# A change to a kernel

A Trainium2 kernel in raw Bass. Each change is traced through the code before it is run; then its result is given, and at the end why.

## The inputs

From the reference program:

~~~python
kernel_name = 'mk_pixart_resid_d2_seqx_r8_7837e1'
~~~

The reference program's inputs, by name, type and shape:

~~~text
x: float32 [16, 128, 128]
cond_1024: float32 [16, 128]
ctx_1024: float32 [16, 77, 128]
L0_xcond_attn1_wq: float32 [128, 1024]
L0_xcond_attn1_wk: float32 [128, 1024]
L0_xcond_attn1_wv: float32 [128, 1024]
L0_xcond_attn1_wo: float32 [1024, 128]
L0_xcond_attn1_bo: float32 [128]
L0_xcond_attn2_wq: float32 [128, 1024]
L0_xcond_attn2_wk: float32 [128, 1024]
L0_xcond_attn2_wv: float32 [128, 1024]
L0_xcond_attn2_wo: float32 [1024, 128]
L0_xcond_attn2_bo: float32 [128]
L0_xcond_ff_w1: float32 [128, 1024]
L0_xcond_ff_b1: float32 [1024]
L0_xcond_ff_w2: float32 [512, 128]
L0_xcond_ff_b2: float32 [128]
L0_xcond_norm1_w: float32 [128, 256]
L0_xcond_norm1_b: float32 [256]
L0_xcond_norm2_w: float32 [128, 256]
L0_xcond_norm2_b: float32 [256]
L0_xcond_norm3_w: float32 [128, 256]
L0_xcond_norm3_b: float32 [256]
L0_ffn_sg: float32 [352, 128]
L0_ffn_su: float32 [352, 128]
L0_ffn_sd: float32 [128, 352]
L0_ffn_rg: float32 [7, 352, 128]
L0_ffn_ru: float32 [7, 352, 128]
L0_ffn_rd: float32 [7, 128, 352]
L0_ffn_wr: float32 [7, 128]
L0_ffn_rb: float32 [7]
L1_xcond_q_mu: float32 [1, 1, 128]
L1_xcond_q_logsig: float32 [1, 1, 128]
L1_xcond_lnkv_g: float32 [128]
L1_xcond_lnkv_b: float32 [128]
L1_xcond_lnq_g: float32 [128]
L1_xcond_lnq_b: float32 [128]
L1_xcond_lnm_g: float32 [128]
L1_xcond_lnm_b: float32 [128]
L1_xcond_lnp_g: float32 [128]
L1_xcond_lnp_b: float32 [128]
L1_xcond_wk: float32 [128, 128]
L1_xcond_bk: float32 [128]
L1_xcond_wv: float32 [128, 128]
L1_xcond_bv: float32 [128]
L1_xcond_wq: float32 [128, 128]
L1_xcond_bq: float32 [128]
L1_xcond_wu: float32 [128, 128]
L1_xcond_bu: float32 [128]
L1_xcond_w1: float32 [128, 128]
L1_xcond_b1: float32 [128]
L1_xcond_w2: float32 [128, 128]
L1_xcond_b2: float32 [128]
L1_ffn_w_gate: float32 [128, 8]
L1_ffn_b_gate: float32 [8]
L1_ffn_W1: float32 [8, 128, 512]
L1_ffn_b1: float32 [8, 512]
L1_ffn_W2: float32 [8, 512, 128]
L1_ffn_b2: float32 [8, 128]
~~~

## The kernel

This version passes the check below. Parts that the changes do not touch are left out, as marked.

~~~python
from contextlib import ExitStack
import concourse.bass as bass
from concourse import mybir
F32 = mybir.dt.float32
I32 = mybir.dt.int32
ALU = mybir.AluOpType
ACT = mybir.ActivationFunctionType
X = mybir.AxisListType.X
P = 128
B = 16
D = 128
C = 77
H = 16
DH = 64
# ... lines 15 to 19 left out
TOK = B * P
EA, IA = 7, 352
CA = -(-IA // P)
EB, FB = 8, 512
NR = (2 * TOK + EA * (P - 1)) // P
NB = (TOK + EB * (P - 1)) // P
SLOT_ITERS = 3
ROW = D + 2
NSLOT = 4
# ... lines 29 to 47 left out
NBANK = 3
RSQRT_STEPS = 11
LN_STEPS = 3
FIRST_LOOPED = 3
def streams(i):
    return {s for s, b in (("A", i), ("B", i - 1), ("C", i - 2), ("N", i + 1)) if 0 <= b < B}
def proj_plan():
    full, done, last, plan = 0, {"act": 0, "dve": 0}, [None] * NBANK, {}
# ... lines 56 to 79 left out
def from_one(eng, sem, count):
    if not isinstance(count, int) or count >= 1:
        eng.wait_ge(sem, count)
# ... lines 83 to 94 left out
def program(nc, A, row_names, out):
    PLAN = proj_plan()
    with ExitStack() as ctx:
        def sb(name, *shape, dt=F32):
            return ctx.enter_context(nc.sbuf_tensor("sb_" + name, list(shape), dt))
# ... lines 100 to 102 left out
        def sem(name):
            return ctx.enter_context(nc.semaphore(name))
# ... lines 105 to 111 left out
        x_sb = sb("x", P, B, D)
# ... lines 113 to 121 left out
        mv_all = sb("mv_all", P, B, 2)
        rsq_all = sb("rsq_all", P, 3, B)
        rstd_all = sb("rstd_all", P, B)
# ... lines 125 to 158 left out
        w2b = sb("w2b", P, EB, FB // P, D)
        spent = gate_up[:, :, :].rearrange("p e n -> p (e n)")
        b1b = spent[:, 0:EB * FB].rearrange("p (e n) -> p e n", e=EB)
        b2b = spent[:, EB * FB:EB * (FB + D)].rearrange("p (e n) -> p e n", e=EB)
        S = sb("S", P, B, D)
        s_rest = sb("s_rest", P, B, D)
        zs = z_all
# ... lines 166 to 177 stand in the diff
        sh_act = hid[:, 0:4 * CA, :].rearrange("p (c b) t -> p c (b t)", c=CA)
        sh_h = [t[:, 0:4 * CA, :].rearrange("p (c b) t -> p c (b t)", c=CA) for t in (S, s_rest)]
        sent = [t.rearrange("p (b d) -> p b d", b=B) for t in (sb("sent", P, B * ROW)[:, :], att_or_sent[:, :])]
        blk_x = sb("blk_x", P, NSLOT, ROW)
        meta = sb("meta", P, NR, 2)
        dest = sb("dest", P, NSLOT, dt=I32)
        blk_xT = sb("blk_xT", P, 2, P)
# ... lines 185 to 190 stand in the diff
        slot1, slot2 = (sb(n, P, B, dt=I32) for n in ("slot1", "slot2"))
        cnt, nblk, cblk, base = (sb(n, P, EB) for n in ("cnt", "nblk", "cblk", "base"))
        bge = sb("bge", 1, NR, EB)
        bex = sb("bex", 1, NR)
        lgmax, nmax, esum, rsum, rcol, nbias = (sb(n, P, B) for n in ("lgmax", "nmax", "esum", "rsum", "rcol", "nbias"))
        rows_a = nc.dram_tensor("rows_a", (NR * P, ROW), F32, kind="Internal").ap()
        rows_b = nc.dram_tensor("rows_b", (NB * P, ROW), F32, kind="Internal").ap()
        back_a = nc.dram_tensor("back_a", (2 * TOK + NR * P, D), F32, kind="Internal").ap()
        back_b = nc.dram_tensor("back_b", (TOK + NB * P, D), F32, kind="Internal").ap()
        wq, wk, wv = ([watt[:, a, j, :] for a in range(2)] for j in range(3))
        wo = [watt[:, a, 3, :].rearrange("p (c n) -> p c n", c=NCH) for a in range(2)]
        R = {}
        at_col = 0
        for name, n in row_names:
            R[name] = rows[:, at_col:at_col + n]
            at_col += n
        wks, wvs, wqTs, wus, w1s, w2s = (slot_w[:, n, :] for n in range(6))
        lnkv_g, lnkv_b, lnq_g, lnq_b, lnm_g, lnm_b, bk, bq, sb1_, bv = (cols[:, 14 + n:15 + n] for n in range(10))
        bank = [ctx.enter_context(nc.psum_tensor(f"bank{n}", [P, 512], F32)) for n in range(8)]
        proj = bank[0:NBANK]
        def quads(t):
            return t[:, :].rearrange("p (h n) -> p h n", h=QH)
# ... lines 213 to 218 left out
        pre_dve = sem("pre_dve")
# ... lines 220 to 231 left out
        ln_step, ln_root = ({s: sem(n + s) for s in ("B", "CA")} for n in ("ln_step", "ln_root"))
# ... lines 233 to 236 left out
        ld_moe, ld_slot, ld_cond, ld_moe_b, zeroed, consts_ready = (
            sem(n) for n in ("ld_moe", "ld_slot", "ld_cond", "ld_moe_b", "zeroed", "consts_ready"))
        pre_slot_full, pre_slot_done = sem("pre_slot_full"), sem("pre_slot_done")
        ctx_step, ctx_rsqrt = sem("ctx_step"), sem("ctx_rsqrt")
        rt_step = {x: sem("rt_step_" + x) for x in "ab"}
# ... lines 242 to 248 stand in the diff
            sem("sh_" + n) for n in ("T_done", "T_ready", "up_done", "act_done", "h_ready", "y_done", "added"))
        xT_done, xT_ready, up_done, act_done, h_ready, hT_done, hT_ready, y_done, y_ready = (
            {x: sem(n + x) for x in "ab"} for n in (
                "xT_done_", "xT_ready_", "up_done_", "act_done_", "h_ready_", "hT_done_", "hT_ready_", "y_done_", "y_ready_"))
        came_back = [sem(f"came_back{g}") for g in range(4)]
        x2_step = sem("x2_step")
# ... lines 255 to 271 stand in the diff
        G = 4
        LANES = ((0, 1), (2, 3))
        def tiles(lane):
            return range(4 * LANES[lane][0], 4 * LANES[lane][-1] + 4)
        NBLK = {"a": NR, "b": NB}
        RANK_BANK = {"a": 7, "b": 2}
        def first_phase_over(eng):
            eng.wait_ge(emptied["dve"], PLAN[B + 1, "logit"][2])
# ... lines 280 to 286 stand in the diff
            def load_x(first, last, sem_):
                sp.dma_start(x_sb[:, first:last, :], A["x"][first:last].rearrange("b s d -> s b d")).then_inc(sem_, 16)
# ... lines 289 to 312 left out
            for t, n, pad in ((rows_a, NR, A["pad_a"]), (rows_b, NB, A["pad_b"])):
                sp.dma_start(t[:, 0:D].rearrange("(n p) d -> p n d", p=P),
                             zeros[:, :].unsqueeze(1).broadcast_to([P, n, D])).then_inc(zeroed, 16)
                sp.dma_start(t[:, D:], pad).then_inc(zeroed, 16)
# ... lines 317 to 326 stand in the diff
                    load(x, src, m, m)
                with sp.Fori(1, rounds) as q:
                    for u in range(NSLOT):
                        load(x, src, NSLOT * q + u, u)
                for m in range(NSLOT * rounds, NBLK[x]):
                    load(x, src, m, m % NSLOT)
                for u in range(NSLOT):
                    sp.wait_ge(returned[x][u], 16 * len(range(u, NBLK[x], NSLOT)))
            sp.wait_ge(scattered["a"], 16 * 2 * B)
# ... lines 336 to 341 left out
            sp.dma_start(spent[:, 0:EB * (FB + D)], A["b12"].partition_broadcast(P)).then_inc(ld_moe_b, 16)
            sp.wait_ge(scattered["b"], 16 * B)
# ... lines 344 to 347 left out
            for g in range(G):
                sp.wait_ge(out_ready, g + 1)
                sp.dma_start(out[4 * g:4 * g + 4].rearrange("b s d -> s b d"),
                             x_sb[:, 4 * g:4 * g + 4, :]).then_inc(out_sem, 16)
            sp.wait_ge(out_sem, 16 * G)
        @block.tensor
        def _(pe):
# ... lines 355 to 369 left out
            pe.wait_ge(pre_dve, PRE_Z1)
            turns(0, 1)
            def use(i, name):
                bank, _, _, free = PLAN[FIRST_LOOPED if not isinstance(i, int) else i, name]
# ... lines 374 to 386 left out
            def turn(i, name, src):
                pe.transpose(use(i, name)[:, 0:P], src[:, :], eye[:, :]).then_inc(proj_full, 1)
# ... lines 389 to 500 left out
            def rank_sums(x, n_exp):
                pe.wait_ge(hot_ready[x], 1)
                pe.wait_ge(ld_moe, 48)
                src = hot[:, 0:n_exp, :].rearrange("p e t -> p (e t)")
# ... lines 505 to 515 left out
            pe.wait_ge(pre_dve, PRE_ALL)
# ... lines 517 to 533 left out
            for g in range(G):
# ... lines 535 to 538 left out
                mm.then_inc(pre_slot_full, 1)
            for stage, (w, src, rowsn) in enumerate(((wks, xinT, P), (wvs, xinT, P), (wqTs, kkT, P))):
                for g in range(G):
                    t = slot_bank()
                    pe.wait_ge(pre_slot_done, (g + 1) if src is xinT else G + g + 1)
                    pe.matmul(t[0:rowsn, 0:4 * C], w, flat(src, g), start=True, stop=True).then_inc(pre_slot_full, 1)
# ... lines 545 to 547 left out
            pe.wait_ge(pre_slot_done, 2 * G)
            for b in range(B):
                mm = pe.matmul(t[0:C, b:b + 1], kkT[:, b, :], bq, start=True, stop=True)
            mm.then_inc(pre_slot_full, 1)
            for g in range(G):
                t = slot_bank()
                pe.wait_ge(pre_slot_done, 2 * G + g + 1)
                for n in range(4):
                    mm = pe.matmul(t[0:C, n * D:(n + 1) * D], vT[:, 4 * g + n, :], wus, start=True, stop=True)
                mm.then_inc(pre_slot_full, 1)
            pe.wait_ge(ld_moe, 48)
            pe.wait_ge(pre_slot_done, 5 * G + 1)
# ... lines 560 to 574 left out
            for g in range(G):
                pe.wait_ge(sh_T_ready, g + 1)
                for c in range(CA):
# ... lines 578 to 583 left out
                    mm.then_inc(sh_up_done, 1)
                    if c == 0 and g >= 1:
                        sh_down(g - 1)
# ... lines 587 to 598 stand in the diff
            def step_a(q, u):
                n, v, here = NSLOT * q + u, 1 - u % 2, u % 2
                if exists(n + 1, NR):
                    e_up = expert_of(expert_a, n + 1, EA)
                if exists(n - 1, NR):
                    e_down = expert_of(expert_a, n - 1, EA)
                if exists(n + 1, NR):
# ... lines 606 to 620 left out
                if exists(n - 1, NR):
                    if is_iteration(n, NR):
                        pe.wait_ge(hT_ready["a"], NR)
# ... lines 624 to 631 left out
            def turn_group(g, ready, count, done, src=zs):
                pe.wait_ge(ready, count)
# ... lines 634 to 636 left out
            def slot_logits(it, lane):
                for g in LANES[lane]:
                    turn_group(g, zq_ready, it * G + g + 1, zqT_done)
                for g in LANES[lane]:
                    pe.wait_ge(zqT_ready, it * G + g + 1)
                    for n in range(4):
                        b = 4 * g + n
                        mm = pe.matmul(quads(bank[2 * g + 1])[0:C, n, :], kq[:, b, :], zsT[:, b, :], start=True, stop=True)
# ... lines 645 to 655 stand in the diff
                    if g == LANES[0][1]:
                        turn_group(g, normed_by_dve, it + 1, zmT_done)
                    else:
                        turn_group(g, zm_ready, it * (G - 1) + max(g, 1), zmT_done)
                for g in LANES[lane]:
                    pe.wait_ge(zmT_ready, it * G + g + 1)
                    pe.matmul(bank[2 * g + 1][:, :], w1s, flat(zsT, g), start=True, stop=True).then_inc(hid_done, 1)
            def slot_mlp(it, lane):
                for g in LANES[lane]:
                    pe.wait_ge(hid_ready, it * G + g + 1)
                    for n in range(4):
# ... lines 667 to 673 stand in the diff
                slot_hidden(it, 0)
                slot_update(it, 1)
                slot_mlp(it, 0)
                slot_hidden(it, 1)
                slot_mlp(it, 1)
            for lane in range(2):
                for g in LANES[lane]:
# ... lines 681 to 720 left out
        def _(act):
# ... lines 722 to 733 left out
            act.wait_ge(pre_dve, PRE_ADA)
            turned(0, 1)
            def empty(i, name, dst, src=None, **kw):
                bank = PLAN[FIRST_LOOPED if not isinstance(i, int) else i, name][0]
                act.wait_ge(proj_full, at(i, lambda j: PLAN[j, name][1]))
                act.activation(dst, src(proj[bank]), kw.pop("f", ACT.Copy), **kw).then_inc(emptied["act"], 1)
# ... lines 740 to 761 left out
            def iteration(i, S):
                unit = units(S)
                for k in range(N_STEPS):
# ... lines 765 to 770 left out
                    if unit(k - 2):
                        s, _, u = unit(k - 2)
                        n = P if s == "A" else C
                        act.wait_ge(T_done, at(i, lambda t: units_before(t) + u + 1))
                        act.activation(probT[0:n, u % 2, :, :], trans[u % 2][0:n, :, :], ACT.Copy).then_inc(probT_ready, 1)
                    if unit(k):
                        s, _, u = unit(k)
                        n = P if s == "A" else C
                        act.wait_ge(sub_done, at(i, lambda t: units_before(t) + u + 1))
                        act.activation(expd[:, u % 2, :, 0:n], shifted[:, u % 2, :, 0:n], ACT.Exp,
                                       scale=DH ** -0.5).then_inc(exp_done, 1)
# ... lines 782 to 784 left out
                    if unit(k - 2) and unit(k - 2)[1] % 2:
                        s, j, u = unit(k - 2)
                        act.wait_ge(pv_done, at(i, lambda t: (units_before(t) + u + 1) // 2))
                        act.activation(oT[s][:, 4 * (j // 2):4 * (j // 2) + 4, :], pvo[:, :, :], ACT.Copy).then_inc(o_kept, 1)
# ... lines 789 to 800 left out
            def from_slot_bank(dst, view, f=ACT.Copy, **kw):
                t = bank[seen[0] % 7]
                seen[0] += 1
                act.wait_ge(pre_slot_full, seen[0])
                act.activation(dst, view(t), f, **kw).then_inc(pre_slot_done, 1)
# ... lines 806 to 813 left out
            act.activation(wgt2[:, :], top2[:, :], ACT.Exp).then_inc(exp_out["a"], 1)
# ... lines 815 to 821 left out
            def sh_turned(g):
                act.wait_ge(sh_T_done, g + 1)
                act.activation(group_of(zsT, g), bank[0][:, :], ACT.Copy).then_inc(sh_T_ready, 1)
            sh_turned(0)
            for g in range(G):
                for c in range(CA):
                    w = min(P, IA - c * P)
                    act.wait_ge(sh_up_done, CA * g + c + 1)
                    from_one(act, sh_h_ready, CA * (g - 1) + c + 1)
# ... lines 831 to 836 stand in the diff
                    act.wait_ge(xT_done[x], m + 1)
                    act.activation(blk_xT[:, u % 2, :], bank[0][:, 0:P], ACT.Copy).then_inc(xT_ready[x], 1)
            def step_a(q, u):
                n, v, here = NSLOT * q + u, 1 - u % 2, u % 2
                turned_rows("a", q, u, NR)
                if exists(n + 1, NR):
                    act.wait_ge(up_done["a"], n + 2)
                    act.activation(blk_act[:, v, 0:IA], bank[1 + v][:, 0:IA], ACT.Silu).then_inc(act_done["a"], 1)
                if exists(n, NR):
# ... lines 846 to 849 left out
                    act.activation(blk_hT[0:IA - full * P, here, full, :], bank[5][0:IA - full * P, full * P:(full + 1) * P],
                                   ACT.Copy).then_inc(hT_ready["a"], 1)
            skewed(act, NR, step_a)
            act.wait_ge(ld_slot, 48)
            act.activation(es_b[:, :], R["q_logsig"], ACT.Exp).then_inc(exp_out["a"], 1)
            def modulated_group(g, done, count, ready, scale, bias):
                act.wait_ge(done, count)
                act.activation(group_of(zsT, g), bank[2 * g][:, :], ACT.Identity, scale=scale, bias=bias).then_inc(ready, 1)
            def normed(lane, stat, count, ready, src=S, dst=zs, groups=2):
                act.wait_ge(stat, count)
                for b in tiles(lane)[:4 * groups]:
                    ins = act.activation(dst[:, b, 0:D], src[:, b, :], ACT.Identity, scale=rstd_all[:, b:b + 1],
                                         bias=nbias[:, b:b + 1])
                    if b % 4 == 3:
                        ins.then_inc(ready, 1)
            def slot_queries(it, lane):
                normed(lane, statq_ready, it * 2 + lane + 1, zq_ready)
                for g in LANES[lane]:
                    modulated_group(g, zqT_done, it * G + g + 1, zqT_ready, lnq_g, lnq_b)
            def slot_exps(it, lane):
                act.wait_ge(nmax_ready, it * 2 + lane + 1)
# ... lines 871 to 877 stand in the diff
                for g in LANES[lane]:
                    modulated_group(g, zmT_done, it * G + g + 1, zmT_ready, lnm_g, lnm_b)
            def slot_gelu(it, lane):
# ... lines 881 to 887 stand in the diff
                normed(0, statm_ready, it * 2 + 1, zm_ready, groups=1)
                slot_turned(it, 0)
                slot_exps(it, 1)
# ... lines 891 to 897 stand in the diff
                    act.wait_ge(z3T_done, g + 1)
                    act.activation(group_of(zsT, g), bank[2 * g][:, :], ACT.Copy).then_inc(z3T_ready, 1)
            act.wait_ge(exp_in["b"], 1)
            act.activation(hot1[:, :, :].rearrange("p e t -> p t e"), hot2[:, :, :].rearrange("p e t -> p t e"),
                           ACT.Exp).then_inc(exp_out["b"], 1)
            def step_b(q, u):
                n, v, here = NSLOT * q + u, 1 - u % 2, u % 2
# ... lines 905 to 911 left out
        def _(dve):
            count, roots = [0], [0]
            def step(ins):
                count[0] += 1
                ins.then_inc(pre_dve, 1)
            def settle():
                dve.wait_ge(pre_dve, count[0])
# ... lines 919 to 1015 left out
            def normed_parts(key, b, parts):
                dve.wait_ge(ln_root[key], b + 1)
                stand()
                for n, src, dst, ready in parts:
                    dve.tensor_scalar(dst[:, :], src, mv[:, n, 0:1], rstd[:, n:n + 1],
                                      ALU.subtract, ALU.mult).then_inc(ready, 1)
            def residual(i, name, dst, rest):
                filled(i, name)
                dve.tensor_tensor(dst, bank_of(i, name)[:, 0:D], rest, ALU.add).then_inc(emptied["dve"], 1)
# ... lines 1025 to 1027 left out
            def softmax_in(i, s, u):
# ... lines 1029 to 1031 left out
                dve.tensor_reduce(smax[:, u % 2, :], s_in, X, ALU.max).then_inc(max_done, 1)
                dve.wait_ge(max_done, at(i, lambda t: units_before(t) + u + 1))
                dve.tensor_tensor(shifted[:, u % 2, :, 0:n], s_in, smax[:, u % 2, :].unsqueeze(2).broadcast_to([P, QH, n]),
                                  ALU.subtract).then_inc(sub_done, 1)
            def softmax_sums(i, s, u):
                n = P if s == "A" else C
                dve.wait_ge(exp_done, at(i, lambda t: units_before(t) + u + 1))
                dve.tensor_reduce(row_sum[:, u % 2, :], expd[:, u % 2, :, 0:n], X, ALU.add).then_inc(row_sum_done, 1)
# ... lines 1040 to 1042 left out
                dve.reciprocal(rden[:, u % 2, :], row_sum[:, u % 2, :]).then_inc(rden_done, 1)
            def iteration(i, S):
                unit = units(S)
                c = i - 2
                for k in range(N_STEPS):
# ... lines 1048 to 1064 left out
                    if k == AT["glu"] and "C" in S:
                        filled(i, "lin")
                        dve.wait_ge(gelu_done, c + 1)
                        for n in range(FF // P):
                            ins = dve.scalar_tensor_tensor(glu[:, n, :], bank_of(i, "lin")[:, n * P:(n + 1) * P],
# ... lines 1070 to 1082 left out
                            parts = [(0, tile(x_sb, c), zC, z_ready["C"])] + parts
# ... lines 1084 to 1098 left out
            def routing(x, n_exp, picks, table, n_blk):
                done, at_step = rt_step[x], [0]
                def link(ins):
                    at_step[0] += 1
                    ins.then_inc(done, 1)
                    dve.wait_ge(done, at_step[0])
# ... lines 1105 to 1150 left out
                if picks == 2:
                    dve.wait_ge(exp_out[x], 1)
# ... lines 1153 to 1157 left out
                link(dve.tensor_tensor(bge[0:1, 0:n_blk, 0:n_exp], R["blocks"][0:1, 0:n_blk].unsqueeze(2).broadcast_to([1, n_blk, n_exp]),
                                       cblk[0:1, 0:n_exp].unsqueeze(1).broadcast_to([1, n_blk, n_exp]), ALU.is_ge))
                link(dve.tensor_reduce(bex[0:1, 0:n_blk], bge[0:1, 0:n_blk, 0:n_exp], X, ALU.add))
                link(dve.tensor_scalar(table[0:1, :], bex[0:1, 0:n_blk], float(n_exp - 1), None, ALU.min))
                dve.sem_inc(table_ready[x], 1)
                if picks == 1:
                    dve.wait_ge(exp_out[x], 1)
                    link(dve.tensor_reduce(top1[:, :], by_t(hot1), X, ALU.add))
# ... lines 1166 to 1172 stand in the diff
                dve.wait_ge(sh_y_done, g + 1)
                dve.tensor_tensor(group(x_sb, g), group(x_sb, g), quads(bank[7])[:, :, :], ALU.add).then_inc(sh_added, 1)
            for g in range(G):
                from_one(dve, sh_y_done, g - 1)
                for c in range(CA):
                    w = min(P, IA - c * P)
                    dve.wait_ge(sh_act_done, CA * g + c + 1)
                    dve.tensor_tensor(sh_h[g % 2][0:w, c, :], bank[1 + CA + c][0:w, :], sh_act[0:w, c, :],
                                      ALU.mult).then_inc(sh_h_ready, 1)
# ... lines 1182 to 1184 left out
            def step_a(q, u):
                n, v, here = NSLOT * q + u, 1 - u % 2, u % 2
                if exists(n + 1, NR):
                    dve.wait_ge(act_done["a"], n + 2)
                    dve.tensor_tensor(blk_h[:, v, 0:IA], bank[3 + v][:, 0:IA], blk_act[:, v, 0:IA],
                                      ALU.mult).then_inc(h_ready["a"], 1)
# ... lines 1191 to 1193 left out
            def leave(x, q, u, t, other, op):
# ... lines 1195 to 1197 left out
                if op == ALU.mult:
                    dve.tensor_scalar(blk_y[:, r, :], t[:, 0:D], other, None, op).then_inc(y_ready[x], 1)
                else:
                    dve.tensor_tensor(blk_y[:, r, :], t[:, 0:D], other, op).then_inc(y_ready[x], 1)
            skewed(dve, NR, step_a)
            class Count:
                def __init__(self, links, roots):
                    self.links0, self.roots0, self.links, self.roots = links, roots, 0, 0
            def link(at_, ins):
                at_.links += 1
                ins.then_inc(sl_step, 1)
                dve.wait_ge(sl_step, at_.links0 + at_.links)
            def measured(at_, lane, src):
                last = tiles(lane)[-1]
# ... lines 1212 to 1223 left out
            def deviations(at_, lane, meanwhile=()):
                c = slice(tiles(lane)[0], tiles(lane)[-1] + 1)
                at_.roots += 1
                dve.tensor_scalar(rsq_all[:, 0, c], mv_all[:, c, 1], EPS, None, ALU.add).then_inc(sl_var, 1)
                for _ in meanwhile:
                    pass
                dve.wait_ge(sl_root, at_.roots0 + at_.roots)
                stand()
            def statistics(at_, lane, src, stat, meanwhile=()):
                for _ in measured(at_, lane, src):
                    pass
# ... lines 1235 to 1252 stand in the diff
                dve.wait_ge(S_ready, last_of(it, lane))
                statistics(at_, lane, S, statq_ready, meanwhile)
            def maxima(at_, it, lane):
                c = slice(tiles(lane)[0], tiles(lane)[-1] + 1)
                for g in LANES[lane]:
                    dve.wait_ge(lg_done, it * G + g + 1)
                    ins = dve.tensor_reduce(lgmax[0:C, 4 * g:4 * g + 4], quads(bank[2 * g + 1])[0:C, :, :], X, ALU.max)
# ... lines 1260 to 1275 stand in the diff
                    for j in range(2):
                        ins = dve.reciprocal(rcol[:, 4 * g + 2 * j:4 * g + 2 * j + 2],
                                             bank[2 * g + j][:, D:2 * (D + 1):D + 1])
                    link(at_, ins)
                    dve.wait_ge(S_rest, it * G + g + 1)
                    for n in range(4):
                        b = 4 * g + n
                        ins = dve.scalar_tensor_tensor(S[:, b, :], bank[2 * g + n // 2][:, (n % 2) * (D + 1):(n % 2) * (D + 1) + D],
                                                       rcol[:, b:b + 1], s_rest[:, b, :], ALU.mult, ALU.add)
                    ins.then_inc(mid_ready, 1)
            def mlp_in(at_, it, lane, meanwhile=()):
                dve.wait_ge(mid_ready, last_of(it, lane))
# ... lines 1288 to 1293 left out
            def mlp_sums(at_, it, lane):
                for g in LANES[lane]:
                    dve.wait_ge(mlp_done, it * G + g + 1)
                    dve.wait_ge(mid_rest, it * G + g + 1)
                    dve.tensor_tensor(group(S, g), quads(bank[2 * g])[:, :, :], group(s_rest, g), ALU.add).then_inc(sum_ready, 1)
# ... lines 1299 to 1330 stand in the diff
            dve.wait_ge(exp_out["a"], 2)
            def x2_sums(lane):
                if lane == 0:
                    for k in range(2):
                        for g in LANES[lane]:
                            dve.wait_ge(came_back[g], 16)
                            dve.tensor_tensor(group(x_sb, g), group(x_sb, g), picked[:, 4 * g:4 * g + 4, k, :],
                                              ALU.add).then_inc(x2_step, 1)
                        dve.wait_ge(x2_step, 2 * k + 2)
                else:
                    dve.wait_ge(x2_by_pool, 4)
# ... lines 1342 to 1361 stand in the diff
            def step_b(q, u):
                n, v, here = NSLOT * q + u, 1 - u % 2, u % 2
                if exists(n + 1, NB):
                    dve.wait_ge(up_done["b"], n + 2)
                    e = expert_of(n + 1)
                    dve.tensor_tensor(blk_h[:, v, :], bank[1 + v][:, :], b1b[:, bass.ds(e, 1), :].rearrange("p a n -> p (a n)"),
# ... lines 1368 to 1373 left out
            for g in range(G):
                dve.wait_ge(came_back[g], 32)
                for b in range(4 * g, 4 * g + 4):
                    ins = dve.scalar_tensor_tensor(x_sb[:, b, :], picked[:, b, 0, :], wgt1[:, b:b + 1], x_sb[:, b, :],
# ... lines 1378 to 1380 left out
        def _(pool):
# ... lines 1382 to 1391 left out
            def iteration(i, S):
# ... lines 1393 to 1398 left out
                if "B" in S:
# ... lines 1400 to 1403 left out
                    pool.tensor_copy(ctxcur[:, :], ctxT[:, bass.ds((i - 1) * C, C)]).then_inc(ctxcur_ready, 1)
                unit = units(S)
                for k in range(N_STEPS):
                    if unit(k - 1):
                        s, _, u = unit(k - 1)
# ... lines 1409 to 1411 left out
                        pool.tensor_tensor(e, e, rden[:, u % 2, :].unsqueeze(2).broadcast_to([P, QH, n]),
                                           ALU.mult).then_inc(norm_done, 1)
# ... lines 1414 to 1417 left out
                    if "C" in S and k == AT["wo2"] + 1:
                        pool.wait_ge(emptied["dve"], at(i, lambda j: PLAN[j, "wo2"][2]))
                        pool.tensor_tensor(xbx[:, :], xb[:, :], tile(x_sb, i - 2), ALU.add).then_inc(xbx_ready, 1)
                if "A" in S:
                    pool.wait_ge(emptied["dve"], at(i, lambda j: PLAN[j, "wo1"][2]))
                    pool.tensor_tensor(tile(x0b, i), xa[:, :], R["bo2"], ALU.add).then_inc(xab_ready, 1)
# ... lines 1424 to 1431 left out
            pool.wait_ge(pre_dve, PRE_Z1)
            add_row(x0b, 0, FIRST_TILES, "bo1").then_inc(rows_added, 1)
            iteration(0, streams(0))
            pool.wait_ge(pre_dve, PRE_ALL)
            add_row(x0b, FIRST_TILES, B, "bo1").then_inc(rows_added, 1)
            add_row(x_sb, 0, B, "ffb2").then_inc(rows_added, 1)
# ... lines 1438 to 1444 left out
            def scatter(x, picks, dst):
                pool.wait_ge(zeroed, 64)
                pool.wait_ge(routed[x], 1)
                for b in range(B):
                    for k, slots in enumerate(picks):
                        pool.indirect_dma_start(dst, bass.IndirectOffsetOnAxis(ap=slots[:, b:b + 1], axis=0),
                                                sent[k][:, b, 0:ROW], None).then_inc(scattered[x], 16)
            def stand():
                pool.sem_inc(fence_pool, 1)
            def send_back(x, dst):
                def step(q, u):
# ... lines 1456 to 1462 stand in the diff
                    m, r = n - 1, (u - 1) % NSLOT
                    if exists(m, NBLK[x]):
                        pool.wait_ge(meta_kept[x], m + 1)
                        from_one(pool, returned[x][r], 16 * (q - (u == 0)))
                        stand()
                        pool.tensor_copy(dest[:, r:r + 1], meta[:, bass.ds(m, 1), 0:1].rearrange("p a n -> p (a n)")).then_inc(
                            dest_ready[x], 1)
                        pool.wait_ge(dest_ready[x], m + 1)
                        pool.wait_ge(y_ready[x], m + 1)
                        stand()
                        pool.indirect_dma_start(dst, bass.IndirectOffsetOnAxis(ap=dest[:, r:r + 1], axis=0),
                                                blk_y[:, r, :], None).then_inc(returned[x][r], 16)
# ... lines 1475 to 1477 left out
            for k in range(2):
                pool.tensor_copy(sent[k][:, :, 0:D], z_all[:, :, :]).then_inc(sent_ready, 1)
                pool.tensor_copy(sent[k][:, :, D], tok_ids[:, k, :]).then_inc(sent_ready, 1)
            pool.wait_ge(sent_ready, 4)
            scatter("a", (slot1, slot2), rows_a)
# ... lines 1483 to 1493 stand in the diff
                    pool.tensor_tensor(group(x_sb, g), group(x_sb, g), picked[:, 4 * g:4 * g + 4, k, :],
                                       ALU.add).then_inc(x2_by_pool, 1)
                pool.wait_ge(x2_by_pool, 2 * k + 2)
            def root(n, lane):
# ... lines 1498 to 1508 stand in the diff
                    pool.tensor_tensor(group(s_rest, g), group(S, g), group(cb2, g), ALU.add).then_inc(mid_rest, 1)
# ... lines 1510 to 1538 stand in the diff
            send_back("b", back_b)
def layout(I):
    import numpy as np
# ... lines 1542 to 1587 left out
~~~

## The check

Each version is built for the chip and then run in the instruction-level simulator with its race detector on. The run must end, and the outputs must be finite and agree with the reference within bounds. A version can fail by a data race, a semaphore race, a deadlock, NaN or inf, wrong values, a read of memory that it has not written, or a refusal by the build. The simulator fills memory that was never written with NaN and refuses most reads of bytes that still belong to an earlier tile.

## Change 1, to the kernel above

~~~diff
--- before.py
+++ after.py
@@ -166,12 +166,15 @@
         zsT = sb("zsT", P, B, P)
         hid = sb("hid", P, B, P)
         att_or_sent = sb("att_or_sent", P, B * ROW)
-        att = att_or_sent[0:C, 0:B * P].rearrange("c (b t) -> c b t", b=B)
+        att = att_or_sent[0:C + 1, 0:B * P].rearrange("c (b t) -> c b t", b=B)
         cb2 = sb("cb2", P, B, D)
         kq = sb("kq", P, B, C)
         kqb = sb("kqb", C, B)
         vu = sb("vu", C, B, D + 1)
         es_b = sb("es_b", P, D)
+        vus = sb("vus", C + 1, B, D + 1)
+        vsumT = sb("vsumT", P, B)
+        vsum = sb("vsum", B, D + 1)
         picked = sb("picked", P, B, 2, D)
         xinT, kkT, vT = (picked[:, 5 * n:5 * n + 5, :, :].rearrange("p b k d -> p (b k d)")[:, 0:B * C].rearrange(
             "p (b c) -> p b c", b=B) for n in range(3))
@@ -185,6 +188,7 @@
         blk_act, blk_h = (hid[:, 8 * n:8 * n + 8, :].rearrange("p (u c) t -> p u (c t)", u=2) for n in range(2))
         blk_hT = zsT[:, 0:8, :].rearrange("p (u c) t -> p u c t", u=2)
         blk_y = sb("blk_y", P, NSLOT, D)
+        rest_b, rest_mu = blk_y[:, 0, :], blk_y[:, 1, :]
         hot1, hot2, hot, run, slot, rt = (sb(n, P, EB, B) for n in ("hot1", "hot2", "hot", "run", "slot", "rt"))
         top1, top2, idx, wgt1, wgt2, slot1f, slot2f = (
             sb(n, P, B) for n in ("top1", "top2", "idx", "wgt1", "wgt2", "slot1f", "slot2f"))
@@ -242,7 +246,10 @@
         hot_ready, rank_done, exp_in, exp_out, routed, table_ready, scattered = (
             {x: sem(n + x) for x in "ab"} for n in (
                 "hot_ready_", "rank_done_", "exp_in_", "exp_out_", "routed_", "table_ready_", "scattered_"))
-        blk_in, returned = ({x: [sem(f"{n}_{x}{u}") for u in range(NSLOT)] for x in "ab"} for n in ("blk_in", "returned"))
+        blk_in = [sem(f"blk_in{u}") for u in range(NSLOT)]
+        returned = {x: [sem(f"returned_{x}{u}") for u in range(NSLOT)] for x in "ab"}
+        def blocks_in(x, r, count):
+            return 16 * (count + (len(range(r, NR, NSLOT)) if x == "b" else 0))
         meta_kept, dest_ready = ({x: sem(n + x) for x in "ab"} for n in ("meta_kept_", "dest_ready_"))
         sent_ready = sem("sent_ready")
         sh_T_done, sh_T_ready, sh_up_done, sh_act_done, sh_h_ready, sh_y_done, sh_added = (
@@ -255,17 +262,17 @@
         sl_step, sl_var, sl_root = sem("sl_step"), sem("sl_var"), sem("sl_root")
         statq_ready, statm_ready, stat3_ready = (
             sem("sl_" + n) for n in ("statq_ready", "statm_ready", "stat3_ready"))
-        zqT_done, zqT_ready, lg_done, nmax_ready, att_exp, att_ready, upd_done, mid_ready, mid_rest = (
+        zqT_done, zqT_ready, lg_done, nmax_ready, att_exp, rsum_ready, vus_ready, upd_done, mid_ready, mid_rest = (
             sem("sl_" + n) for n in ("zqT_done", "zqT_ready", "lg_done", "nmax_ready", "att_exp",
-                                     "att_ready", "upd_done", "mid_ready", "mid_rest"))
+                                     "rsum_ready", "vus_ready", "upd_done", "mid_ready", "mid_rest"))
         zmT_done, zmT_ready, hid_done, hid_ready, mlp_done, sum_ready, S_ready, S_rest = (
             sem("sl_" + n) for n in ("zmT_done", "zmT_ready", "hid_done", "hid_ready", "mlp_done",
                                      "sum_ready", "S_ready", "S_rest"))
         zq_ready, zm_ready, z3_ready = (sem(n + "_ready") for n in ("sl_zq", "sl_zm", "z3"))
         normed_by_dve = sem("normed_by_dve")
+        stats_ready, zs_ready, zg_ready = (sem("sl_" + n) for n in ("stats_ready", "zs_ready", "zg_ready"))
         x3_ready, z3T_done, z3T_ready, lgb_done = (
             sem(n) for n in ("x3_ready", "z3T_done", "z3T_ready", "lgb_done"))
-        fin_step = sem("fin_step")
         x2_by_pool = sem("x2_by_pool")
         fence, fence_pool = sem("fence"), sem("fence_pool")
         out_ready = sem("out_ready")
@@ -280,7 +287,7 @@
             eng.wait_ge(z_kept, B + 1)
         N_SMALL = 4
         FIRST_TILES = 4
-        PRE_Z1, PRE_ADA, PRE_ALL = 6, 7, 13
+        PRE_Z1, PRE_ADA, PRE_ALL, PRE_VSUM = 6, 7, 13, 14
         block = ctx.enter_context(nc.Block())
         @block.sync
         def _(sp):
@@ -317,10 +324,12 @@
             first_phase_over(sp)
             sp.dma_start(cb2[:, :, :].rearrange("p b d -> p (b d)"),
                          A["cond"].rearrange("b d -> (b d)").partition_broadcast(P)).then_inc(ld_cond, 16)
+            sp.wait_ge(pre_slot_done, 5 * G + 2)
+            sp.dma_start(vus[C:C + 1, :, :], vsum[:, :].unsqueeze(0)).then_inc(ld_cond, 16)
             def load(x, src, m, u):
                 from_one(sp, xT_done[x], m - NSLOT + 1)
                 from_one(sp, meta_kept[x], m - NSLOT + 1)
-                sp.dma_start(blk_x[:, u, 0:ROW], src[bass.ds(m * P, P), 0:ROW]).then_inc(blk_in[x][u], 16)
+                sp.dma_start(blk_x[:, u, 0:ROW], src[bass.ds(m * P, P), 0:ROW]).then_inc(blk_in[u], 16)
             def load_blocks(x, src):
                 rounds = NBLK[x] // NSLOT
                 for m in range(NSLOT):
@@ -587,12 +596,15 @@
                     if c == 1 and g + 1 < G:
                         sh_turn(g + 1)
             sh_down(G - 1)
+            pe.wait_ge(pre_dve, PRE_VSUM)
+            pe.matmul(bank[1][0:B, 0:D], vsumT[:, :], wus, start=True, stop=True).then_inc(pre_slot_full, 1)
             pe.wait_ge(sh_added, G)
+            pe.wait_ge(pre_slot_done, 5 * G + 2)
             pe.wait_ge(table_ready["a"], 1)
             def turn_rows(x, q, u):
                 m, r = NSLOT * q + u + 2, (u + 2) % NSLOT
                 if exists(m, NBLK[x]):
-                    pe.wait_ge(blk_in[x][r], 16 * (q + 1 + (u + 2) // NSLOT))
+                    pe.wait_ge(blk_in[r], blocks_in(x, r, q + 1 + (u + 2) // NSLOT))
                     pe.transpose(bank[0][:, 0:P], blk_x[:, r, 0:D], eye[:, :]).then_inc(xT_done[x], 1)
             def expert_of(table, m, n_exp):
                 return pe.value_load(table[0:1, bass.ds(m, 1)], min_val=0, max_val=n_exp - 1)
@@ -645,11 +657,11 @@
                     mm.then_inc(lg_done, 1)
             def slot_update(it, lane):
                 for g in LANES[lane]:
-                    pe.wait_ge(att_ready, it * G + g + 1)
+                    pe.wait_ge(vus_ready, it * G + g + 1)
                     for n in range(4):
                         b = 4 * g + n
                         mm = pe.matmul(bank[2 * g + n // 2][:, (n % 2) * (D + 1):(n % 2 + 1) * (D + 1)],
-                                       att[:, b, :], vu[:, b, :], start=True, stop=True)
+                                       att[:, b, :], vus[:, b, :], start=True, stop=True)
                     mm.then_inc(upd_done, 1)
             def slot_hidden(it, lane):
                 for g in LANES[lane]:
@@ -667,7 +679,7 @@
                         mm = pe.matmul(quads(bank[2 * g])[:, n, :], hid[:, 4 * g + n, :], w2s, start=True, stop=True)
                     mm.then_inc(mlp_done, 1)
             pe.wait_ge(y_ready["a"], NR)
-            with pe.Fori(0, SLOT_ITERS) as it:
+            for it in range(SLOT_ITERS):
                 slot_logits(it, 0)
                 slot_update(it, 0)
                 slot_logits(it, 1)
@@ -831,6 +843,8 @@
                     act.activation(sh_act[0:w, c, :], bank[1 + c][0:w, :], ACT.Silu).then_inc(sh_act_done, 1)
                     if c == 1 and g + 1 < G:
                         sh_turned(g + 1)
+            act.wait_ge(pre_slot_full, 5 * G + 2)
+            act.activation(vsum[:, 0:D], bank[1][0:B, 0:D], ACT.Copy).then_inc(pre_slot_done, 1)
             def turned_rows(x, q, u, nblk):
                 m = NSLOT * q + u + 2
                 if exists(m, nblk):
@@ -871,7 +885,7 @@
                 for g in LANES[lane]:
                     for n in range(4):
                         b = 4 * g + n
-                        ins = act.activation(att[:, b, :], quads(bank[2 * g + 1])[0:C, n, :], ACT.Exp,
+                        ins = act.activation(att[0:C, b, :], quads(bank[2 * g + 1])[0:C, n, :], ACT.Exp,
                                              bias=nmax[0:C, b:b + 1], accum_out=esum[0:C, b:b + 1])
                     ins.then_inc(att_exp, 1)
             def slot_turned(it, lane):
@@ -881,7 +895,11 @@
                 for g in LANES[lane]:
                     act.wait_ge(hid_done, it * G + g + 1)
                     act.activation(group_of(hid, g), bank[2 * g + 1][:, :], ACT.Gelu, bias=sb1_).then_inc(hid_ready, 1)
-            with act.Fori(0, SLOT_ITERS) as it:
+            def slot_out(n, lane, src):
+                normed(lane, stats_ready, n * 2 + lane + 1, zs_ready, src=src)
+            slot_out(0, 0, x_sb)
+            slot_out(0, 1, x_sb)
+            for it in range(SLOT_ITERS):
                 slot_queries(it, 0)
                 slot_exps(it, 0)
                 slot_queries(it, 1)
@@ -891,7 +909,9 @@
                 slot_gelu(it, 0)
                 normed(1, statm_ready, it * 2 + 2, zm_ready)
                 slot_turned(it, 1)
+                slot_out(it + 1, 0, S)
                 slot_gelu(it, 1)
+                slot_out(it + 1, 1, S)
             for lane in range(2):
                 normed(lane, stat3_ready, lane + 1, z3_ready, x_sb, sent[0], groups=2 - lane)
                 for g in LANES[lane]:
@@ -1166,7 +1186,11 @@
                     link(dve.reciprocal(wgt1[:, :], top1[:, :]))
             first_phase_over(dve)
             dve.memset(vu[:, :, D:D + 1], 1.0)
+            dve.memset(vsum[:, D:D + 1], float(C))
             routing("a", EA, 2, expert_a, NR)
+            dve.wait_ge(pre_slot_done, 3 * G)
+            step(dve.tensor_reduce(vsumT[:, :], vT, X, ALU.add))
+            assert count[0] == PRE_VSUM
             def group(t, g):
                 return t[:, 4 * g:4 * g + 4, :]
             def add_shared(g):
@@ -1235,18 +1259,16 @@
                 deviations(at_, lane, meanwhile)
                 c = slice(tiles(lane)[0], tiles(lane)[-1] + 1)
                 dve.scalar_tensor_tensor(nbias[:, c], mv_all[:, c, 0], -1.0, rstd_all[:, c], ALU.mult, ALU.mult).then_inc(stat, 1)
-            def scaled(at_, lane, src, scale, shift):
-                def centred():
-                    for b in tiles(lane):
-                        ins = dve.scalar_tensor_tensor(S[:, b, :], src[:, b, :], mv_all[:, b, 0:1], scale, ALU.subtract, ALU.mult)
-                        if b == tiles(lane)[-1]:
-                            link(at_, ins)
-                        yield
-                deviations(at_, lane, centred())
-                for b in tiles(lane):
-                    ins = dve.scalar_tensor_tensor(S[:, b, :], S[:, b, :], rstd_all[:, b:b + 1], shift, ALU.mult, ALU.add)
-                    if b % 4 == 3:
-                        ins.then_inc(S_ready, 1)
+            def centred(at_, lane, meanwhile=()):
+                deviations(at_, lane, meanwhile)
+                c = slice(tiles(lane)[0], tiles(lane)[-1] + 1)
+                dve.scalar_tensor_tensor(nbias[:, c], mv_all[:, c, 0], -1.0, rstd_all[:, c],
+                                         ALU.mult, ALU.mult).then_inc(stats_ready, 1)
+            def slots_in(n, lane, shift):
+                for g in LANES[lane]:
+                    dve.wait_ge(zg_ready, n * G + g + 1)
+                    dve.tensor_tensor(group(S, g), group(zs, g), shift.unsqueeze(1).broadcast_to([P, 4, D]),
+                                      ALU.add).then_inc(S_ready, 1)
             def last_of(it, lane):
                 return it * G + LANES[lane][-1] + 1
             def queries(at_, it, lane, meanwhile=()):
@@ -1260,16 +1282,10 @@
                 link(at_, ins)
                 link(at_, dve.scalar_tensor_tensor(nmax[0:C, c], lgmax[0:C, c], -1.0, kqb[:, c], ALU.mult, ALU.subtract))
                 dve.tensor_tensor(nmax[0:C, c], nmax[0:C, c], kqb[:, c], ALU.add).then_inc(nmax_ready, 1)
-            def shares(at_, it, lane):
+            def shares(it, lane):
                 for g in LANES[lane]:
                     dve.wait_ge(att_exp, it * G + g + 1)
-                    link(at_, dve.reciprocal(rsum[0:C, 4 * g:4 * g + 4], esum[0:C, 4 * g:4 * g + 4]))
-                    yield
-                    for b in range(4 * g, 4 * g + 4):
-                        ins = dve.tensor_scalar(att[:, b, :], att[:, b, :], rsum[0:C, b:b + 1], 1e-8, ALU.mult, ALU.add)
-                        if b % 4 == 3:
-                            ins.then_inc(att_ready, 1)
-                        yield
+                    dve.reciprocal(rsum[0:C, 4 * g:4 * g + 4], esum[0:C, 4 * g:4 * g + 4]).then_inc(rsum_ready, 1)
             def updates(at_, it, lane):
                 for g in LANES[lane]:
                     dve.wait_ge(upd_done, it * G + g + 1)
@@ -1299,32 +1315,33 @@
                     yield
                 dve.wait_ge(sum_ready, last_of(it, lane))
                 yield from measured(at_, lane, S)
-            def mlp_out(at_, lane):
-                scaled(at_, lane, S, R["lnp_g"], R["lnp_b"])
             def layer1_in(at_, lane, meanwhile=()):
                 dve.wait_ge(S_ready, last_of(SLOT_ITERS, lane))
                 for g in LANES[lane]:
                     dve.tensor_tensor(group(x_sb, g), group(x_sb, g), group(S, g), ALU.add).then_inc(x3_ready, 1)
                 dve.wait_ge(x3_ready, LANES[lane][-1] + 1)
                 statistics(at_, lane, x_sb, stat3_ready, meanwhile)
-            def slot_round(at_, it, last):
+            def slot_round(at_, it, shift, last):
                 maxima(at_, it, 0)
-                queries(at_, it, 1, shares(at_, it, 0))
+                slots_in(it, 1, shift)
+                queries(at_, it, 1)
+                shares(it, 0)
                 updates(at_, it, 0)
                 mlp_in(at_, it, 0)
                 normed_here(LANES[0][1], S, zs)
                 maxima(at_, it, 1)
-                for _ in shares(at_, it, 1):
-                    pass
+                shares(it, 1)
                 updates(at_, it, 1)
                 mlp_in(at_, it, 1, mlp_sums(at_, it, 0))
-                mlp_out(at_, 0)
+                centred(at_, 0)
+                slots_in(it + 1, 0, R["lnp_b"])
                 if last:
                     layer1_in(at_, 0, mlp_sums(at_, it, 1))
                 else:
                     queries(at_, it + 1, 0, mlp_sums(at_, it, 1))
-                mlp_out(at_, 1)
+                centred(at_, 1)
                 if last:
+                    slots_in(it + 1, 1, R["lnp_b"])
                     layer1_in(at_, 1)
                     normed_here(G - 1, x_sb, sent[0])
             setup = Count(0, 0)
@@ -1342,20 +1359,16 @@
                 yield from measured(setup, lane, x_sb)
             for _ in x2_sums(0):
                 pass
-            scaled(setup, 0, x_sb, es_b[:, :], R["q_mu"])
-            queries(setup, 0, 0, x2_sums(1))
-            scaled(setup, 1, x_sb, es_b[:, :], R["q_mu"])
-            LINKS, ROOTS = 26, 6
-            with dve.Fori(0, SLOT_ITERS - 1) as it:
-                inner = Count(it * LINKS + setup.links, it * ROOTS + setup.roots)
-                slot_round(inner, it, False)
-                assert (inner.links, inner.roots) == (LINKS, ROOTS)
-            slot_round(Count((SLOT_ITERS - 1) * LINKS + setup.links, (SLOT_ITERS - 1) * ROOTS + setup.roots),
-                       SLOT_ITERS - 1, True)
+            centred(setup, 0, x2_sums(1))
+            centred(setup, 1)
+            slots_in(0, 0, R["q_mu"])
+            queries(setup, 0, 0)
+            for it in range(SLOT_ITERS):
+                slot_round(setup, it, R["lnp_b"] if it else R["q_mu"], it == SLOT_ITERS - 1)
             dve.wait_ge(lgb_done, 1)
             dve.tensor_tensor(logits[:, :, :], bank[1][:, 0:B * EB].rearrange("p (b e) -> p b e", b=B),
-                              R["b_gate"].unsqueeze(1).broadcast_to([P, B, EB]), ALU.add).then_inc(fin_step, 1)
-            dve.wait_ge(fin_step, 1)
+                              R["b_gate"].unsqueeze(1).broadcast_to([P, B, EB]), ALU.add).then_inc(x3_ready, 1)
+            dve.wait_ge(x3_ready, G + 1)
             routing("b", EB, 1, expert_b, NB)
             def expert_of(m):
                 return dve.value_load(expert_b[0:1, bass.ds(m, 1)], min_val=0, max_val=EB - 1)
@@ -1456,7 +1469,7 @@
                     n = NSLOT * q + u
                     m, r = n + 2, (u + 2) % NSLOT
                     if exists(m, NBLK[x]):
-                        pool.wait_ge(blk_in[x][r], 16 * (q + 1 + (u + 2) // NSLOT))
+                        pool.wait_ge(blk_in[r], blocks_in(x, r, q + 1 + (u + 2) // NSLOT))
                         stand()
                         pool.tensor_copy(meta[:, bass.ds(m, 1), :].rearrange("p a n -> p (a n)"),
                                          blk_x[:, r, D:ROW]).then_inc(meta_kept[x], 1)
@@ -1483,11 +1496,13 @@
             send_back("a", back_a)
             def group(t, g):
                 return t[:, 4 * g:4 * g + 4, :]
-            pool.wait_ge(ld_cond, 16)
+            pool.wait_ge(ld_cond, 32)
             for g in range(G):
                 ins = pool.tensor_tensor(group(cb2, g), group(cb2, g), R["b2"].unsqueeze(1).broadcast_to([P, 4, D]), ALU.add)
             ins.then_inc(sent_ready, 1)
             pool.wait_ge(sent_ready, 5)
+            pool.wait_ge(scattered["a"], 16 * 2 * B)
+            pool.memset(att_or_sent[2 * 32:P, 0:B * P], 1e-8)
             for k in range(2):
                 for g in LANES[1]:
                     pool.wait_ge(came_back[g], 16)
@@ -1498,11 +1513,22 @@
                 c = slice(tiles(lane)[0], tiles(lane)[-1] + 1)
                 pool.wait_ge(sl_var, n)
                 pool.tensor_tensor(rstd_all[:, c], rsq_all[:, 0, c], halves[:, c], ALU.pow).then_inc(sl_root, 1)
-            def keep_slots(it, lane):
-                for g in LANES[lane]:
-                    pool.wait_ge(S_ready, it * G + g + 1)
-                    pool.tensor_tensor(group(s_rest, g), group(S, g), R["bu"].unsqueeze(1).broadcast_to([P, 4, D]),
-                                       ALU.add).then_inc(S_rest, 1)
+            def scaled_slots(n, lane, scale, rest, kept=True):
+                for g in LANES[lane]:
+                    pool.wait_ge(zs_ready, n * G + g + 1)
+                    pool.tensor_tensor(group(zs, g), group(zs, g), scale.unsqueeze(1).broadcast_to([P, 4, D]),
+                                       ALU.mult).then_inc(zg_ready, 1)
+                if kept:
+                    for g in LANES[lane]:
+                        pool.wait_ge(zg_ready, n * G + g + 1)
+                        pool.tensor_tensor(group(s_rest, g), group(zs, g), rest.unsqueeze(1).broadcast_to([P, 4, D]),
+                                           ALU.add).then_inc(S_rest, 1)
+            def shared_values(it, lane):
+                for g in LANES[lane]:
+                    pool.wait_ge(rsum_ready, it * G + g + 1)
+                    pool.tensor_tensor(vus[0:C, 4 * g:4 * g + 4, :], vu[:, 4 * g:4 * g + 4, :],
+                                       rsum[0:C, 4 * g:4 * g + 4].unsqueeze(2).broadcast_to([C, 4, D + 1]),
+                                       ALU.mult).then_inc(vus_ready, 1)
             def keep_mid(it, lane):
                 for g in LANES[lane]:
                     pool.wait_ge(mid_ready, it * G + g + 1)
@@ -1510,29 +1536,32 @@
             def slot_round(it, last):
                 n = 3 + 6 * it
                 root(n + 1, 1)
+                shared_values(it, 0)
                 keep_mid(it, 0)
                 root(n + 2, 0)
+                shared_values(it, 1)
                 keep_mid(it, 1)
                 root(n + 3, 1)
                 root(n + 4, 0)
-                if not last:
-                    keep_slots(it + 1, 0)
+                scaled_slots(it + 1, 0, R["lnp_g"], rest_b, not last)
                 root(n + 5, 0)
                 root(n + 6, 1)
-                if not last:
-                    keep_slots(it + 1, 1)
+                scaled_slots(it + 1, 1, R["lnp_g"], rest_b, not last)
             root(1, 0)
-            keep_slots(0, 0)
-            root(2, 0)
-            root(3, 1)
-            keep_slots(0, 1)
-            with pool.Fori(0, SLOT_ITERS - 1) as it:
-                slot_round(it, False)
-            slot_round(SLOT_ITERS - 1, True)
+            root(2, 1)
+            pool.tensor_tensor(rest_b, R["bu"], R["lnp_b"], ALU.add)
+            pool.tensor_tensor(rest_mu, R["bu"], R["q_mu"], ALU.add).then_inc(sent_ready, 1)
+            pool.wait_ge(sent_ready, 6)
+            pool.wait_ge(exp_out["a"], 2)
+            scaled_slots(0, 0, es_b[:, :], rest_mu)
+            root(3, 0)
+            scaled_slots(0, 1, es_b[:, :], rest_mu)
+            for it in range(SLOT_ITERS):
+                slot_round(it, it == SLOT_ITERS - 1)
             root(3 + 6 * SLOT_ITERS + 1, 1)
             pool.wait_ge(scattered["a"], 16 * 2 * B)
             pool.tensor_copy(sent[0][:, :, D], tok_ids[:, 2, :]).then_inc(sent_ready, 1)
-            pool.wait_ge(sent_ready, 6)
+            pool.wait_ge(sent_ready, 7)
             pool.wait_ge(z3_ready, G - 1)
             pool.wait_ge(normed_by_dve, SLOT_ITERS + 1)
             scatter("b", (slot1,), rows_b)
~~~

### Trace

1. The hunks in order.
- `att` becomes 78 rows. New buffers are `vus`, `vsumT` and `vsum`.
- `rest_b` and `rest_mu` alias `blk_y` slots 0 and 1.
- `blk_in` becomes four semaphores shared by "a" and "b", with `blocks_in` giving the counts.
- `att_ready` is replaced by `rsum_ready` and `vus_ready`; `stats_ready`, `zs_ready` and `zg_ready` are added; `fin_step` goes. `PRE_VSUM` is 14.
- SP gains a wait and a DMA into `vus` row 77.
- PE gains a matmul into bank 1 and act gains a copy to `vsum`. DVE gains a memset and a reduce.
- The updates read `vus`. The act part gains `slot_out`.
- On DVE, `scaled` becomes `centred` plus `slots_in`, and `shares` shrinks.
- Pool gains a memset, `scaled_slots` and `shared_values`. All slot loops are unrolled.

2. Shared `blk_in`. NR = (4096+889)//128 = 38 and NB = 3064//128 = 23. Loads of "a" on slots 0 to 3 number 10, 10, 9, 9. `blocks_in("b", 0, 1)` is 16*11 and slot 3 gives 16*10. Could a "b" load meet an "a" wait? `load_blocks("a")` ends with `sp.wait_ge(returned[x][u], ...)`, which needs every "a" block turned, kept and returned. Within a phase, block m waits for `xT_done` and `meta_kept` of block m-4, so each semaphore has one DMA in flight.

3. The vsum chain. `pre_slot_done` counts 4 for xinT, 8 after kkT, 12 after vT, 16 after kq, 17 after kqb and 21 after vu. The DVE wait `3 * G` = 12 covers vT. The reduce of `vT` [128,16,77] over X gives `vsumT` [128,16]. The `pre_dve` count goes from 13 to 14, and the assert agrees if PRE_ALL is the last count. The matmul of [128,16] with `wus` [128,128] gives [16,128] in bank 1. Is bank 1 free? `sh_down(G - 1)` needs the last DVE products, and each waits for `sh_act_done`, so act has finished reading bank 1. The act copy waits for 22 and raises `pre_slot_done` to 22. PE waits for 22 before block work reuses bank 1. `vT` lies in `picked`, which is refilled only after the "a" blocks return.

4. Can SP's new wait for 22 close a cycle? It needs PE past `sh_down`, act past the shared expert and DVE past routing "a". None of the printed waits there needs a block load, which is what SP issues next. Lines 560 to 574 are left out, so their waits are not seen.

5. The DMA `vus[C:C+1, :, :]` from `vsum[:, :].unsqueeze(0)`. Both shapes are [1,16,129]. Column 128 holds 77.0 from the DVE memset, ordered before through `pre_dve` 14. The source's partitions stand in dim 1 behind a dim of size 1. The Trainium skill's DMA rules say that a non-leading dim stepping whole partitions on the SBUF side is mis-addressed, because the partition comes from dim 0. Read literally, source rows 1 to 15 would come from partition 0 past `vsum`, which can be unwritten bytes. With the size-1 dim dropped, the partition dim leads and the copy is right. The skill speaks of the slowest dim that is not of size 1 when it chooses engines, but does not say whether a size-1 leading dim is dropped for partitions. This stays open.

6. Row 77 of `att`. `pool.memset(att_or_sent[2 * 32:P, 0:B * P], 1e-8)` covers partitions 64 to 127, a legal start. The scatter reading `sent[1]` is finished by the new wait for 16*32. Act writes rows 64 to 76 only after `nmax_ready`, which follows DVE's `sl_root` wait and thus Pool's root after the memset. The root finishes when all eight cores have signalled, and each core takes its shares in order. PE reads row 77 after `vus_ready`, also later on Pool. Row 77 of `vus` is covered by `ld_cond` 32, the full sum of two DMAs.

7. The algebra. Before, (e*r + 1e-8) multiplied vu. Now e multiplies vu*r, and 1e-8 multiplies the sum of vu over 77 rows. The last column gives the same, since its sum is 77. PE's contraction is over 78 rows on both operands.

8. Root numbers. DVE asks in setup for centred 0, centred 1 and queries 0: roots 1, 2, 3. A round asks for queries lane 1, mlp_in 0, mlp_in 1, centred 0, queries or layer1 of lane 0, and centred 1: n+1 to n+6 with n = 3+6*it. Pool runs the same order with lanes 1,0,1,0,0,1. The last one is 22 on lane 1, matching `layer1_in(at_, 1)`.

9. Does round 0 run through? DVE passes maxima 0 after act's `slot_queries(0, 0)`, then `slots_in(0, 1)` waits for `zg_ready` 4, which Pool raises before root 4. DVE then gives `rsum_ready` 1 and 2, Pool gives `vus_ready` and PE updates. At the end, centred 0 gives `stats_ready` 3. Act reaches `slot_out(1, 0, S)` after `slot_turned(it, 1)`, which does not need centred 0. Pool scales, DVE gets `S_ready` 5 and 6, and then act's `slot_gelu(it, 1)` frees `mlp_sums(1)`. Centred 1 follows and frees `slot_out(1, 1, S)`. Round 1 shifts the counts of `zg_ready`, `rsum_ready`, `vus_ready` and `S_ready` by 4. In the last round `S_ready` reaches 14 and then 16, which `last_of(3, lane)` asks.

10. Does act overwrite `zs` while Pool still reads it for `s_rest`? Act's query write waits for `statq_ready`. Lane 0's needs root 3 (later n+5), which Pool issues after both rest additions; lane 1's needs root n+1, after `scaled_slots(it, 1)`. DVE's own read of `zs` precedes its statistics. Conversely, `slot_out(it + 1, ...)` follows `mlp_done`, so PE has transposed the old `zs`.

11. `s_rest`: the new write for lane 0 needs `zg_ready`, which follows DVE's sums on that lane. `rstd_all` and `nbias` are replaced only after `S_ready`, which follows act's `zs_ready`. `rsum` is rewritten a round later, after `mid_ready`. The `vus` rewrite follows PE's next logits, issued after the old update.

12. `rest_b` and `rest_mu`. The `blk_y` DMAs are over, since Pool has passed `came_back`, which SP raises after all `returned`. The rows `bu`, `q_mu` and `lnp_b` are loaded: Pool waits for `ld_rows` 32 before `iteration(0, streams(0))`. The `sent_ready` counts are 5, 6, 7. Phase b writes `blk_y` after the last `S_rest`.

13. The router uses `x3_ready` 5 in place of `fin_step`; DVE alone gave the first four. Semaphores: five new ones, less `att_ready`, `fin_step` and four `blk_in`, are one fewer. SBUF grows by about 8.8 KB; the total cannot be formed.

14. Weighing. The counts and orders of the rebuilt slot rounds close. The riskiest new access is the `unsqueeze(0)` source of step 5. The riskiest reuse otherwise is `zs` between Pool and act, closed by `root(3, 0)` and `root(n + 5, 0)` standing after `scaled_slots`. A pass is forecast.

Verdict before the run: it passes the check (chance of passing: 75 in 100).

### Result

The version was refused by the build.

~~~text
ValueError: I-86: neuron-cc cannot compile the DMA traced at kernel.py:328. Its source access pattern on sb_vsum is [[1, 1], [129, 16], [1, 129]] ([step, count] in elements, after Bass reshaped it to match the other side), starting at element 0. Dim 0 has a step of 1, but dim 0 on SB visits partitions, which are 129 elements apart in this tensor. To stay inside one partition, make that partition dim 0 with a count of 1 and put the steps in later dims, for example tile[p : p + 1, :].rearrange("o (a b) -> o a b", b=...). To visit several partitions, step a multiple of 129 elements, or issue one DMA for each step of dim 0.
  line 1615, in kernel: r = run_bass_kernel_spmd(nc, [arrays], core_ids=[0])
~~~

## Trying a fix

Step 5 found it: `vsum[:, :].unsqueeze(0)` gives I-86's [[1, 1], [129, 16], [1, 129]] on `sb_vsum`, whose partition step 129 stands in dim 1. A repair needs partitions in dim 0 on both sides: one DMA per row, and Pool's `ld_cond` count raised from 32 to 272.

~~~diff
--- before.py
+++ after.py
@@ -326,5 +326,6 @@
                          A["cond"].rearrange("b d -> (b d)").partition_broadcast(P)).then_inc(ld_cond, 16)
             sp.wait_ge(pre_slot_done, 5 * G + 2)
-            sp.dma_start(vus[C:C + 1, :, :], vsum[:, :].unsqueeze(0)).then_inc(ld_cond, 16)
+            for b in range(B):
+                sp.dma_start(vus[C:C + 1, b, :], vsum[b:b + 1, :]).then_inc(ld_cond, 16)
             def load(x, src, m, u):
                 from_one(sp, xT_done[x], m - NSLOT + 1)
@@ -1497,5 +1498,5 @@
             def group(t, g):
                 return t[:, 4 * g:4 * g + 4, :]
-            pool.wait_ge(ld_cond, 32)
+            pool.wait_ge(ld_cond, 16 * (B + 1))
             for g in range(G):
                 ins = pool.tensor_tensor(group(cb2, g), group(cb2, g), R["b2"].unsqueeze(1).broadcast_to([P, 4, D]), ALU.add)
~~~

Each DMA now moves 129 contiguous elements between one partition of `vsum` and partition 77 of `vus`, so dim 0 has a count of 1 on its own partition. Seventeen DMAs give 272, the full sum Pool waits for. No space is added. The remaining risk is a fault in the rebuilt slot rounds that the refused build never let run, or a left-out wait on `ld_cond`; the printed orders close, so a pass is likely. Chance of passing: 77 in 100.

The patched version failed with a data race.

~~~text
RaceCondition: Serialization hazard (Pool instruction with Q7 core 0 writing SBUF partitions 64-79 then Pool instruction with Q7 core 4 writing SBUF partitions 64-79): the earlier instruction is Pool instruction #408 and engine Pool is only synchronized with Pool instructions through #407 when the current instruction issues; two Q7 cores both reading, or both writing, the same 16 SBUF partitions at the same time can corrupt data and hang the Pool engine (seen on trn2 hardware). Make the Pool engine wait for the earlier instruction's completion before it issues the current one.
Earlier instruction:
I-8178 :  PL Memset wait:S[scattered_a]>=512 out=[dt.float32@sb_att_or_sent_set+133120:[[2080, 64], [1, 2048]]] mode=Const constant=841731191 
Current instruction:
[cut]
~~~

### A second try, on top of the first

The run shows the first fault gone: the build accepts the row DMAs, and a hazard it hid now shows. Pool instruction #408, the Memset I-8178, starts at partition 64, so Q7 core 0 writes partitions 64-79. The next Pool instruction has core 4 on them; its text is cut, but the next printed one is the `x_sb` addition, which starts at partition 0. Pool waits through #407 only, and `came_back` says nothing of the memset. Step 6 missed Pool's own next instruction. `pool.memset(att_or_sent[2 * 32:P, 0:B * P], 1e-8)` set this off. A repair needs a completion wait directly after it. `sent_ready` serves: the memset makes it 6, and the later waits become 7 and 8. No other printed Pool compute line starts past partition 0.

~~~diff
--- before.py
+++ after.py
@@ -1504,5 +1504,6 @@
             pool.wait_ge(sent_ready, 5)
             pool.wait_ge(scattered["a"], 16 * 2 * B)
-            pool.memset(att_or_sent[2 * 32:P, 0:B * P], 1e-8)
+            pool.memset(att_or_sent[2 * 32:P, 0:B * P], 1e-8).then_inc(sent_ready, 1)
+            pool.wait_ge(sent_ready, 6)
             for k in range(2):
                 for g in LANES[1]:
@@ -1553,5 +1554,5 @@
             pool.tensor_tensor(rest_b, R["bu"], R["lnp_b"], ALU.add)
             pool.tensor_tensor(rest_mu, R["bu"], R["q_mu"], ALU.add).then_inc(sent_ready, 1)
-            pool.wait_ge(sent_ready, 6)
+            pool.wait_ge(sent_ready, 7)
             pool.wait_ge(exp_out["a"], 2)
             scaled_slots(0, 0, es_b[:, :], rest_mu)
@@ -1563,5 +1564,5 @@
             pool.wait_ge(scattered["a"], 16 * 2 * B)
             pool.tensor_copy(sent[0][:, :, D], tok_ids[:, 2, :]).then_inc(sent_ready, 1)
-            pool.wait_ge(sent_ready, 7)
+            pool.wait_ge(sent_ready, 8)
             pool.wait_ge(z3_ready, G - 1)
             pool.wait_ge(normed_by_dve, SLOT_ITERS + 1)
~~~

Pool now issues nothing after the memset until all its cores have finished, so core 4 cannot meet core 0 on partitions 64-79. The `sent_ready` counts become 4, 5, 6, 7 and 8, all raised and awaited by Pool in the printed lines, so no cycle arises. The slot rounds have still not been shown to run to the end; a second race there or a left-out user of `sent_ready` is the remaining risk. A pass is more likely than not. Chance of passing: 77 in 100.

The patched version passed the check.

The run confirms that the row DMAs build, that the hazard at the memset is gone and that the unrolled slot rounds end with right values; the patched version was not run on a chip. Both patches cure their faults. They give up the single row copy and let Pool start nothing beside the memset. Step 6's "each core takes its shares in order" concerns completion; it does not say that a core keeps its partitions.

## Why change 1 failed

The rule for the refused operand is in the message: on SBUF, dim 0 of an access pattern visits the partitions, which are 129 elements apart in `vsum`, and here dim 0 has a step of 1. The Trainium skill's DMA page gives the reason: the partition is taken from dim 0, and later steps stay inside that partition's row. It says that such patterns build and that neuron-cc rejects only the plain transposed form; here the build refused this form too.

For the memset, Q7 cores are counted from the operand's start partition, and program order alone does not keep two cores off the same 16 partitions. Before the change every printed Pool compute operand started at partition 0, so each core kept its own partitions.

On a chip. The build refuses this version, so no program exists and nothing reaches a chip.

The trace in hindsight. Step 5 quoted the operand and the rule that decides it, then left the matter open by supposing that the size-1 dim might be dropped. Step 14 turned the open question into a pass. The pattern could be written out from `vsum = sb("vsum", B, D + 1)`: after `unsqueeze(0)` the partitions stand in dim 1. The factor 1e-8 has no bearing on whether the operand is legal.

Step 6's argument holds for act's writes to rows 64 to 76 and PE's read of row 77: the root's completion needs all eight cores, and each has done its share of the memset by then. What it missed is Pool's own next instruction. Partition 64 is a legal start, but that instruction, issued before any root, starts at partition 0 and so gives the memset's partitions to other cores. The run of the first try flagged this, and the patched version waits there.

To carry over. When an SBUF operand of a DMA, source or destination, has been through an `unsqueeze` or rearrange, write out its [step, count] list and check that the partitions are still in dim 0. When a Pool operand starts past partition 0, count the Q7 cores from its start, and put a wait for completion or an explicit drain before and after it where another Pool instruction that may still be running has another core also reading, or also writing, the same 16 partitions.
